# Macaron block: two mixture-of-experts layers around causal multi-head attention

A Trainium2 kernel in raw Bass, and a series of changes to it. Each change is traced through the code, then its result is given.

The kernel adds a half-weighted mixture-of-experts layer to `x`, then causal attention, then a second half-weighted expert layer, for four batches of 256 tokens. The expert work is cut into 128 units of four parts, and the PE, ACT and vector queues follow the same sequence: part `q` of unit `u`, then the router, attention and weight-preparation steps that `AFTER` lists for that part. PE computes products and transposes into PSUM, ACT evaluates functions and writes most high halves of split operands, the vector engine does most of the elementwise work and most low halves, GPSIMD does side jobs such as `p_lo`, and SP moves data. Two job banks alternate by job number, ordered by `job_filled`, `job_copied` and the two `job_drained` semaphores. The expert pipeline is ordered by counting semaphores such as `gu_done`, `h_ready`, `tr_done`, `ht_ready`, `dn_done` and `x_added`, and most units from `PLAIN` on run in hardware loops.

## The inputs

The reference program's inputs, by name, type and shape:

~~~text
L0_attn_x: float32 [4, 256, 256]
L0_attn_Wq: float32 [256, 256]
L0_attn_Wk: float32 [256, 16]
L0_attn_Wv: float32 [256, 16]
L0_attn_Wo: float32 [256, 256]
L0_attn_bo: float32 [256]
L0_ffn_gate_weight: float32 [32, 256]
L0_ffn_gate_up_proj: float32 [32, 192, 256]
L0_ffn_down_proj: float32 [32, 256, 96]
L0_ffn_similarity: float32 [32, 32]
~~~

## The kernel

This version passes the check below. Parts that the changes do not touch are left out, as marked.

~~~python
import concourse.bass as bass
from concourse import mybir
from contextlib import ExitStack
P = 128
B, T, C = 4, 256, 256
NT = B * T // P
BT = T // P
KC = C // P
E, F = 32, 96
TOP, PRIM = 8, 4
SEC = TOP - PRIM
H, D = 16, 16
HB = P // D
EG = 4
G = E // EG
GC = EG * 2 * F
HC = GC // 2
FC = EG * F // P
RB = GC // P
STEPS = RB // 2 + FC
BIG = -1.0e30
EPS = 1e-5
HP = H // 2
HG = 4
VC = 3 * D + 1
SHIFT = 8.0
SMS = H // 4 + H // 2
MOVES = 3 * (H // HB)
PHASE = G * BT
ALL = 2 * B * PHASE
GU_BANKS = 3
JOBS_OF = {"GW": 1, "LNc": 1, "R1a": 1, "R1t": 1, "R2a": 1, "R2b0": 1, "R2b1": 1, "QK": 2, "SMT": 1,
           "OU1": 1, "OU2": 1, "PREP": 1} | {f"PS{w}": 2 for w in range(HP)} | {f"SM{m}": 1 for m in range(SMS)}
SPLIT = ("GW", "LNc", "QK", "PREP", "SMT")
PARTS = 4
LN = (("LNa", 0), ("LNb", 3), ("LNc", 6))
ROUTE = (("R1a", 9), ("R1t", 12), ("R1b", 15), ("R1c", 18), ("R2a", 21), ("R2b0", 24), ("R2b1", 25), ("R2c", 27), ("R2d", 30))
SM_AT, PS_AT = 22, 45
ATTEND = ((("QK", 10),) + tuple((f"SM{m}", SM_AT + m) for m in range(SMS)) + (("SMT", SM_AT + SMS),)
          + tuple((f"PS{w}", PS_AT + PARTS * w) for w in range(HP)) + tuple((f"PV{w}", PS_AT + PARTS * w + 3) for w in range(HP))
          + tuple((f"OUn{i}", PS_AT + PARTS * 2 * (i + 1)) for i in range(H // HG))
          + (("OU1", PS_AT + PARTS * HP + 2), ("OU2", PS_AT + PARTS * HP + 5)))
AGAIN = PS_AT + PARTS * HP + 8
FIRST_ROUTER = {1: 4, 2: 36, 3: 92}
PREP_PARTS = (0, 1, 3)
def make_schedule():
    before = [("LNa", 0), ("GW", 0), ("LNb", 0), ("LNc", 0), ("R1a", 0), ("PREP", 0), ("R1t", 0), ("PREP", 1),
              ("R1b", 0), ("R1c", 0), ("PREP", 2), ("R2a", 0), ("PREP", 3), ("R2b0", 0), ("R2b1", 0), ("PREP", 4), ("R2c", 0),
              ("PREP", 5), ("R2d", 0)]
    after = {}
    for b, start in FIRST_ROUTER.items():
        for name, off in LN + ROUTE:
            after.setdefault(start + off, []).append((name, b))
    for b in range(B):
        start = PARTS * (PHASE * (b + 1) + 2) - 1
        for name, off in LN:
            after.setdefault(start + off, []).append((name, B + b))
            after.setdefault(start + AGAIN + off, []).append((name, 2 * B + b))
        for name, off in ATTEND:
            after.setdefault(start + off, []).append((name, b))
        for name, off in ROUTE:
            after.setdefault(start + AGAIN + off, []).append((name, B + b))
    per_slot = len(PREP_PARTS)
    for m in range(STEPS * (G - 1)):
        after.setdefault(PARTS * (m // per_slot) + PREP_PARTS[m % per_slot], []).append(("PREP", STEPS + m))
    return before, after
BEFORE, AFTER = make_schedule()
TANH_SLOTS = {part // PARTS for part in AFTER for name, _ in AFTER[part] if name[0:2] == "PS"}
PLAIN = (max(AFTER) // PARTS // BT + 1) * BT
ORDER = BEFORE + [step for part in sorted(AFTER) for step in AFTER[part]]
def buffer_users(names):
    users = [step for step in ORDER if step[0] in names]
    return dict(zip(users[1:], users))
WORK_BEFORE = buffer_users(("LNb", "LNc", "QK", "R2b0", "R2b1", "R2d", "OU1", "OU2"))
for partner, name in (("LNb", "LNc"), ("OU1", "OU2")):
    assert all(before[0] == partner for step, before in WORK_BEFORE.items() if step[0] == name)
for chain in (("LNa", "LNb", "LNc"), ("R1a", "R1t", "R1b", "R1c", "R2a", "R2b0", "R2b1", "R2c", "R2d")):
    assert all(before[0] == chain[chain.index(step[0]) - 1] for step, before in buffer_users(chain).items())
def number_jobs():
    job, copy, seq, jobs, copies, seen = {}, {}, {}, 0, 0, {}
    for step in ORDER:
        for i in range(JOBS_OF.get(step[0], 0)):
            job[step, i] = jobs
            jobs += 1
        if step[0] in SPLIT:
            copy[step] = copies
            copies += 1
        seq[step] = seen.get(step[0], 0)
        seen[step[0]] = seq[step] + 1
    return job, copy, seq
JOB, COPY, SEQ = number_jobs()
def phase_of(u):
    return u // PHASE % B, u % PHASE // BT, u % BT
def macaron(nc, x_in, wq, wk, wv, wo, bo, gate_w, gate_up, down, sim, out):
    f32, f32r, u32 = mybir.dt.float32, mybir.dt.float32r, mybir.dt.uint32
    bf16, f16 = mybir.dt.bfloat16, mybir.dt.float16
    ALU, ACT, AX = mybir.AluOpType, mybir.ActivationFunctionType, mybir.AxisListType.X
# ... lines 98 to 101 left out
    q_dram = nc.dram_tensor("q_dram", (B, 2, P, H // HB, T), f32, kind="Internal").ap()
    with ExitStack() as ctx:
        def sb(name, shape, dt, stack=ctx):
            return stack.enter_context(nc.sbuf_tensor(name, shape, dt))
        def sem(name):
            return ctx.enter_context(nc.semaphore(name))
# ... lines 108 to 164 left out
        def bank(name):
            return ctx.enter_context(nc.psum_tensor(name, [P, 512], f32))
# ... lines 167 to 177 left out
        ident_ready, consts_ready, attn_w_ready = sem("ident_ready"), sem("consts_ready"), sem("attn_w_ready")
        dve_chain = sem("dve_chain")
        job_filled = sem("job_filled")
        job_copied = sem("job_copied")
        job_drained = [sem("job_drained0"), sem("job_drained1")]
        var_ready, rstd_ready, xn_ready = sem("var_ready"), sem("rstd_ready"), sem("xn_ready")
        router_exp, onehot_ready, cw_ready = sem("router_exp"), sem("onehot_ready"), sem("cw_ready")
        p_hi_ready, p_ready, v_ready = sem("p_hi_ready"), sem("p_ready"), sem("v_ready")
        probs_used, pv_read = sem("probs_used"), sem("pv_read")
        gu_done, gate_done = sem("gu_done"), sem("gate_done")
        h_ready = sem("h_ready")
        tr_done, ht_hi_ready, ht_ready = sem("tr_done"), sem("ht_hi_ready"), sem("ht_ready")
        dn_done, x_added = sem("dn_done"), sem("x_added")
        block = ctx.enter_context(nc.Block())
        def base(b):
            return 64 * (b % 2)
        def filled(eng, step, i=0):
            eng.wait_ge(job_filled, JOB[step, i] + 1)
        def drained(eng, step, i=0):
            j = JOB[step, i]
            eng.wait_ge(job_drained[j % 2], j // 2 + 1)
        def job_bank(step, i=0):
            return job_banks[JOB[step, i] % 2][:, :]
        def drained_sem(step, i=0):
            return job_drained[JOB[step, i] % 2]
        def prep_parts(s, bank_):
            if s < RB // 2:
                return [(raw_gu[:, 2 * s + r, k * P:(k + 1) * P], bank_[:, (k * 2 + r) * P:(k * 2 + r + 1) * P])
                        for k in range(KC) for r in range(2)]
            j = s - RB // 2
            flat = raw_d[:, :, :, :].rearrange("p k e f -> p k (e f)")
            return [(flat[:, k, j * P:(j + 1) * P], bank_[:, k * P:(k + 1) * P]) for k in range(KC)]
        def prep_out(w_gu, w_d, s, bank_):
            g, s = s // STEPS, s % STEPS
            if s < RB // 2:
                return (w_gu[:, g, :, 2 * s * P:2 * (s + 1) * P],
                        bank_[:, 0:4 * P].rearrange("p (k n) -> p k n", k=KC))
            return w_d[:, g, s - RB // 2, :], bank_[:, 0:KC * P]
        def sm_chunk(m):
            return (0, 4 * m, 4, P) if m < H // 4 else (1, 2 * (m - H // 4), 2, T)
        def work_free(eng, me):
# ... lines 219 to 228 left out
            elif name == "QK":
                eng.wait_ge(q_out, 32 * (n + 1))
        def walk(part, step, plain_group, last):
            def slot(u, loop):
                for q in range(PARTS):
                    part(q, u, *phase_of(u), loop)
                    for name, n in AFTER.get(PARTS * u + q, ()):
                        step(name, n)
# ... lines 237 to 246 left out
                    u, g = u + BT, 1
                plain_group(u - g * BT, b, g)
                u += (G - g) * BT
            last()
        @block.sync
        def _(sp):
            for b in range(B):
                sp.dma_start(x[:, BT * b:BT * (b + 1), :], x_rows[:, BT * b:BT * (b + 1), :]).then_inc(x_loaded[b], 16)
                if b == 0:
                    sp.dma_start(raw_gu[:], gate_up_rows[0]).then_inc(gu_loaded, 16)
                    for k in range(KC):
                        sp.dma_start(raw_d[:, k], down_rows[0, k]).then_inc(d_loaded, 16)
            sp.dma_start(bo_row, bo.rearrange("(a c) -> a c", a=1)).then_inc(wo_loaded, 16)
            sp.dma_start(wo_sb[:], wo.rearrange("(k p) n -> p k n", p=P)).then_inc(wo_loaded, 16)
            sp.dma_start(probs[:, 0:KC * C].rearrange("p (k n) -> p k n", k=KC),
                         wq.rearrange("(k p) n -> p k n", p=P)).then_inc(raw_loaded, 16)
            raw_kv = probs[:, KC * C:KC * (C + 2 * D)].rearrange("p (k n) -> p k n", k=KC)
            sp.dma_start(raw_kv[:, :, 0:D], wk.rearrange("(k p) n -> p k n", p=P)).then_inc(raw_loaded, 16)
            sp.dma_start(raw_kv[:, :, D:2 * D], wv.rearrange("(k p) n -> p k n", p=P)).then_inc(raw_loaded, 16)
            for g in range(1, G):
                filled(sp, ("PREP", (g - 1) * STEPS + RB // 2 - 1))
                sp.dma_start(raw_gu[:], gate_up_rows[g]).then_inc(gu_loaded, 16)
                filled(sp, ("PREP", g * STEPS - 1))
                for k in range(KC):
                    sp.dma_start(raw_d[:, k], down_rows[g, k]).then_inc(d_loaded, 16)
            for b in range(B):
                drained(sp, ("QK", b), 0)
                if b == 0:
                    filled(sp, ("PREP", G * STEPS - 1))
                if b >= 2:
                    sp.wait_ge(probs_used, HP * (b - 1))
                for m, part in enumerate((q_hi, q_lo)):
                    sp.dma_start(q_dram[b, m].rearrange("p a t -> p (a t)"), part.bitcast(f32)).then_inc(q_out, 16)
                sp.wait_ge(q_out, 32 * (b + 1))
                for row, m in ((0, 0), (D, 1), (2 * D, 0)):
                    for blk in range(H // HB):
# ... lines 283 to 285 left out
                for m, part in enumerate((neg_hi, neg_lo)):
                    row = base(b) + 3 * D + m
                    sp.dma_start(qs[row:row + 1, :, :].bitcast(f32), part.bitcast(f32)).then_inc(max_moved, 16)
            for t in range(NT):
                b, i = t // BT, t % BT
                sp.wait_ge(x_added, PHASE * (B + b + 1) - BT + i + 1)
                sp.dma_start(out_rows[:, t, :], x[:, t, :]).then_inc(out_stored, 16)
            sp.wait_ge(out_stored, 16 * NT)
        @block.gpsimd
        def _(pool):
            steps = [0]
            def link(ins):
                steps[0] += 1
                ins.then_inc(pool_chain, 1)
                pool.wait_ge(pool_chain, steps[0])
            def rsqrt(n):
                pool.wait_ge(var_ready, n + 1)
                nc.gpsimd.tensor_tensor(rstd[:], var_eps[:], minus_half[:], ALU.pow).then_inc(rstd_ready, 1)
            nc.gpsimd.memset(sim_bd[:], 0.0).then_inc(sim_cleared, 1)
            link(nc.gpsimd.memset(ident[:], 0.0))
            link(nc.gpsimd.memset(minus_half[:], -0.5))
# ... lines 307 to 314 left out
            rsqrt(0)
            pool.wait_ge(sim_loaded, 16 * SEC)
            nc.gpsimd.affine_select(out=sim_bd[:], in_=sim_bd[:], compare_op=ALU.not_equal, fill=1.0,
                                    base=0, pattern=[[-1, P]], channel_multiplier=1).then_inc(consts_ready, 1)
# ... lines 319 to 326 left out
            link(nc.gpsimd.memset(ks[96:128, :].bitcast(f32), 1.0))
            pool.wait_ge(raw_loaded, 16 * 3)
            link(nc.gpsimd.memset(wk_hi[:].bitcast(f32), 0.0))
            link(nc.gpsimd.memset(wk_lo[:].bitcast(f32), 0.0))
# ... lines 331 to 345 left out
            def split_v(n):
                drained(pool, ("QK", n), 1)
                if n >= 2:
                    pool.wait_ge(probs_used, HP * (n - 1))
                a, b, c = (v3[:, n % 2, :, m * D:(m + 1) * D] for m in range(3))
                link(nc.gpsimd.tensor_copy(a, v_raw[:]))
                link(nc.gpsimd.tensor_tensor(v_raw[:], v_raw[:], a, ALU.subtract))
                link(nc.gpsimd.tensor_copy(b, v_raw[:]))
                nc.gpsimd.tensor_tensor(c, v_raw[:], b, ALU.subtract).then_inc(v_ready, 1)
            def rest_of_probs(m):
                pool.wait_ge(p_hi_ready, m + 1)
                if m >= 1:
                    pool.wait_ge(probs_used, m)
                nc.gpsimd.tensor_tensor(p_lo[:], probs[:], p_hi[:], ALU.subtract).then_inc(p_ready, 1)
            for name, n in ORDER[1:]:
                if name == "LNa":
                    rsqrt(SEQ[name, n])
                elif name[0:2] == "PS":
                    rest_of_probs(HP * n + int(name[2:]))
                elif name == "QK":
                    split_v(n)
        @block.scalar
        def _(act):
            def copy(out_, in_, scale=1.0):
                return nc.scalar.activation(out_, in_, ACT.Copy, scale=scale)
            act.dma_start(attn[0:E, 0, :], gate_w).then_inc(gate_loaded, 16)
            act.wait_ge(sim_cleared, 1)
            for n in range(SEC):
                act.dma_start(sim_bd[n * E:(n + 1) * E, n * E:(n + 1) * E], sim).then_inc(sim_loaded, 16)
            def step(name, n):
                me = (name, n)
                if name == "PREP":
                    filled(act, me)
                    o, i = prep_out(wgu_hi, wd_hi, n, job_bank(me))
                    copy(o, i).then_inc(job_copied, 1)
                elif name == "GW":
                    filled(act, me)
                    copy(gw_hi[:].rearrange("p k e -> p (k e)"), job_bank(me)[:, 0:KC * E]).then_inc(job_copied, 1)
                elif name == "LNc":
                    filled(act, me)
                    cols = slice(T * (n % B), T * (n % B + 1))
                    copy(xt_hi[:, :, cols], job_bank(me).rearrange("p (k n) -> p k n", k=KC)).then_inc(job_copied, 1)
                elif name == "R1a":
                    filled(act, me)
                    if n >= 1:
                        filled(act, ("R2b1", n - 1))
                    copy(logits_t, job_bank(me)[0:E, 0:T]).then_inc(drained_sem(me), 1)
                elif name == "R1t":
                    drained(act, me)
                    nc.scalar.activation(pr[:], pr[:], ACT.Exp).then_inc(router_exp, 1)
                elif name == "R2a":
                    filled(act, me)
                    copy(onehot_t[:], job_bank(me)[:, 0:P].bitcast(bf16).rearrange("p (i n) -> p i n", i=BT))\
                        .then_inc(drained_sem(me), 1)
                elif name == "QK":
                    filled(act, me, 0)
                    work_free(act, me)
                    copy(q_hi, job_bank(me, 0), scale=D ** -0.5).then_inc(job_copied, 1)
                elif name == "SMT":
                    filled(act, me)
                    if n >= 1:
                        act.wait_ge(max_moved, 32 * n)
                    nc.scalar.activation(neg_hi, job_bank(me)[0:H, 0:T], ACT.Copy, bias=SHIFT).then_inc(job_copied, 1)
                elif name[0:2] == "PS":
                    w = int(name[2:])
                    if n == 0 and w == 0:
                        act.wait_ge(attn_w_ready, 1)
                    for half, (lo, hi) in enumerate(((0, 2 * T), (2 * T, 3 * T))):
                        filled(act, me, half)
                        if half == 0 and HP * n + w >= 1:
                            act.wait_ge(p_ready, HP * n + w)
                        nc.scalar.activation(probs[:, lo:hi], job_bank(me, half)[:, 0:hi - lo], ACT.Exp)\
                            .then_inc(drained_sem(me, half), 1)
                    for half in range(2):
                        drained(act, me, half)
                    if HP * n + w >= 1:
                        act.wait_ge(probs_used, HP * n + w)
                    copy(p_hi[:], probs[:]).then_inc(p_hi_ready, 1)
                elif name == "OU1":
                    filled(act, me)
                    work_free(act, me)
                    copy(attn_t, job_bank(me).rearrange("p (i n) -> p i n", i=BT)).then_inc(drained_sem(me), 1)
            def gate(a, u, i, loop):
                act.wait_ge(gu_done, u * 2 + a + 1)
                if a == 0 and not (isinstance(u, int) and u < 2):
                    act.wait_ge(tr_done, u - 1)
                src = gu_banks[(2 * i + a) if loop else (2 * u + a) % GU_BANKS]
                gate_cols = src[:, 0:HC].rearrange("p (e n) -> p e n", e=2)[:, :, 0:F]
                if isinstance(u, int) and u in TANH_SLOTS:
                    nc.scalar.activation(h[:, i, 2 * a:2 * a + 2, :], gate_cols, ACT.Tanh, scale=0.5).then_inc(gate_done, 1)
                else:
                    nc.scalar.activation(h[:, i, 2 * a:2 * a + 2, :], gate_cols, ACT.Silu).then_inc(gate_done, 1)
            def keep_hi(u, i):
                act.wait_ge(tr_done, u + 1)
                if not (isinstance(u, int) and u < 2):
                    act.wait_ge(dn_done, u - 1)
                copy(ht_hi[:, i, :], tr_bank[:, 0:FC * P]).then_inc(ht_hi_ready, 1)
            def part(q, u, b, g, i, loop):
                if q < 2:
                    gate(q, u, i, loop)
                elif q == 2 and not (isinstance(u, int) and u < 1):
                    keep_hi(u - 1, 1 - i)
            def plain_group(u0, b, g0):
                with act.Fori(g0, G) as g:
                    for i in range(BT):
                        for q in range(PARTS):
                            part(q, g * BT + (u0 + i), b, g, i, True)
            walk(part, step, plain_group, lambda: keep_hi(ALL - 1, 1))
        @block.vector
        def _(dve):
            steps = [0]
            V = nc.vector
            def link(ins):
                steps[0] += 1
                ins.then_inc(dve_chain, 1)
                dve.wait_ge(dve_chain, steps[0])
            four = [P, BT, SEC, PRIM]
            def choose(n, b, oh, w8):
                link(V.tensor_reduce(best[:], cand[:], AX, ALU.max))
                link(V.tensor_tensor(pick[:], cand[:], best[:, :, :, None].to_broadcast(four), ALU.is_equal))
                link(V.tensor_tensor(pick[:], pick[:], rank[:, None, None, :].to_broadcast(four), ALU.mult))
                V.tensor_scalar(best[:], best[:], 0.5, None, ALU.is_ge)
                link(V.tensor_reduce(gain[:], pick[:], AX, ALU.max))
                V.tensor_tensor(moved[:], best[:], w8[:, :, PRIM:TOP], ALU.mult)
                link(V.tensor_tensor(pick[:], pick[:], gain[:, :, :, None].to_broadcast(four), ALU.is_equal))
                V.tensor_tensor(slot_w[:, :, PRIM:TOP], w8[:, :, PRIM:TOP], moved[:], ALU.subtract)
                link(V.tensor_tensor(pick[:], pick[:], moved[:, :, :, None].to_broadcast(four), ALU.mult))
                link(V.tensor_reduce(gain[:], pick[:].rearrange("p i j k -> p i k j"), AX, ALU.add))
                link(V.tensor_tensor(slot_w[:, :, 0:PRIM], w8[:, :, 0:PRIM], gain[:], ALU.add))
            def compare(me, i, oh):
                prod4 = prod.rearrange("p (j k e) -> p j k e", j=SEC, k=PRIM)
                rows = job_bank(me)[:, 0:P].rearrange("p (j e) -> p j e", j=SEC)
                V.tensor_tensor(prod4, rows[:, :, None, :].to_broadcast([P, SEC, PRIM, E]),
                                oh[:, i, None, 0:PRIM, :].to_broadcast([P, SEC, PRIM, E]), ALU.mult)\
                    .then_inc(drained_sem(me), 1)
                drained(dve, me)
                link(V.tensor_reduce(cand[:, i], prod4, AX, ALU.add))
            def step(name, n):
                me = (name, n)
                b, oh, w8 = n % B, onehot[:], top[:]
                if name == "PREP":
                    dve.wait_ge(job_copied, COPY[me] + 1)
                    o, i = prep_out(wgu_lo, wd_lo, n, job_bank(me))
                    o_hi, _ = prep_out(wgu_hi, wd_hi, n, job_bank(me))
                    V.tensor_tensor(o, i, o_hi.bitcast(f32), ALU.subtract).then_inc(drained_sem(me), 1)
                elif name == "GW":
                    dve.wait_ge(job_copied, COPY[me] + 1)
                    V.tensor_tensor(gw_lo[:].rearrange("p k e -> p (k e)"), job_bank(me)[:, 0:KC * E],
                                    gw_hi[:].rearrange("p k e -> p (k e)").bitcast(f32), ALU.subtract)\
                        .then_inc(drained_sem(me), 1)
                elif name == "LNa":
                    if n < B:
                        dve.wait_ge(x_loaded[b], 16)
                    elif n < 2 * B:
                        dve.wait_ge(x_added, PHASE * (b + 1))
                    else:
                        drained(dve, ("OU2", b))
# ... lines 503 to 507 left out
                    link(ins)
                    V.tensor_scalar(var_eps[:], mv[:, :, 1], EPS, None, ALU.add).then_inc(var_ready, 1)
                elif name == "LNb":
                    dve.wait_ge(rstd_ready, SEQ[me] + 1)
# ... lines 512 to 516 left out
                elif name == "LNc":
                    dve.wait_ge(job_copied, COPY[me] + 1)
                    cols = slice(T * b, T * (b + 1))
                    V.tensor_tensor(xt_lo[:, :, cols], job_bank(me).rearrange("p (k n) -> p k n", k=KC),
                                    xt_hi[:, :, cols].bitcast(f32), ALU.subtract).then_inc(drained_sem(me), 1)
                    drained(dve, me)
                elif name == "R1t":
                    filled(dve, me)
                    logits = job_bank(me)[:, 0:BT * E].rearrange("p (i e) -> p i e", i=BT)
                    link(V.tensor_reduce(pmax[:], logits, AX, ALU.max))
                    V.tensor_tensor(pr[:], logits, pmax[:, :, None].to_broadcast([P, BT, E]), ALU.subtract)\
                        .then_inc(drained_sem(me), 1)
                elif name == "R1b":
                    dve.wait_ge(router_exp, n + 1)
                    link(V.tensor_reduce(total[:], pr[:], AX, ALU.add))
                    link(V.reciprocal(total[:], total[:]))
                    link(V.tensor_tensor(pr[:], pr[:], total[:, :, None].to_broadcast([P, BT, E]), ALU.mult))
                    for i in range(BT):
                        ins = V.max(w8[:, i, :], pr[:, i, :])
                    link(ins)
                    for i in range(BT):
                        ins = V.max_index(top_i[:, i, :], w8[:, i, :], pr[:, i, :])
                    link(ins)
                    link(V.tensor_copy(top_f[:], top_i[:]))
                elif name == "R1c":
                    if n == 0:
                        dve.wait_ge(consts_ready, 1)
                    V.tensor_tensor(oh, top_f[:, :, :, None].to_broadcast([P, BT, TOP, E]),
                                    iota[:, None, None, :].to_broadcast([P, BT, TOP, E]), ALU.is_equal)\
                        .then_inc(onehot_ready, 1)
                    link(V.tensor_reduce(total[:], w8, AX, ALU.add))
                    link(V.tensor_scalar(total[:], total[:], 1e-12, None, ALU.max))
                    link(V.reciprocal(total[:], total[:]))
                    link(V.tensor_tensor(w8, w8, total[:, :, None].to_broadcast([P, BT, TOP]), ALU.mult))
                elif name[0:3] == "R2b":
                    filled(dve, me)
                    work_free(dve, me)
                    compare(me, int(name[3]), oh)
                elif name == "R2c":
# ... lines 556 to 563 left out
                elif name == "QK":
                    dve.wait_ge(job_copied, COPY[me] + 1)
                    V.scalar_tensor_tensor(q_lo, job_bank(me, 0), D ** -0.5, q_hi.bitcast(f32),
                                           ALU.mult, ALU.subtract).then_inc(drained_sem(me, 0), 1)
                    filled(dve, me, 1)
                    if n == 0:
# ... lines 570 to 572 left out
                    if n >= 2:
                        dve.wait_ge(probs_used, HP * (n - 1))
                    kv = job_bank(me, 1)
                    o = base(n)
                    link(V.tensor_copy(ks[o:o + 3 * D, :], kv[o:o + 3 * D, 0:T]))
                    low = slice(o + 2 * D, o + 3 * D)
                    V.tensor_tensor(ks[low, :], kv[low, 0:T], ks[low, :].bitcast(f32), ALU.subtract)
                    V.tensor_copy(v_raw[:], kv[:, T:T + BT * D].rearrange("p (i d) -> p i d", i=BT))\
                        .then_inc(drained_sem(me, 1), 1)
                elif name == "SMT":
                    dve.wait_ge(job_copied, COPY[me] + 1)
                    if n >= 1:
                        filled(dve, ("OU1", n - 1))
                    V.scalar_tensor_tensor(neg_lo, job_bank(me)[0:H, 0:T], SHIFT, neg_hi.bitcast(f32),
                                           ALU.add, ALU.subtract).then_inc(drained_sem(me), 1)
                elif name[0:2] == "SM":
                    i, hh, heads, _ = sm_chunk(int(name[2:]))
                    filled(dve, me)
                    V.tensor_reduce(neg_max[:, i, hh:hh + heads], job_bank(me).rearrange("p (a n) -> p a n", a=heads),
                                    AX, ALU.max, negate=True).then_inc(drained_sem(me), 1)
                elif name[0:3] == "OUn":
                    g = int(name[3])
                    dve.wait_ge(probs_used, HP * n + (g + 1) * HG // 2)
                    if g == 0:
                        dve.wait_ge(max_moved, 32 * (n + 1))
# ... lines 598 to 602 left out
                        .then_inc(pv_read, 1)
                elif name == "OU2":
                    filled(dve, me)
                    tiles = slice(BT * n, BT * (n + 1))
                    V.tensor_tensor(x[:, tiles, :], job_bank(me).rearrange("p (i c) -> p i c", i=BT), x[:, tiles, :],
                                    ALU.add).then_inc(drained_sem(me), 1)
            def weigh(a, u, b, g, i, loop):
                if isinstance(u, int) and u % PHASE == 0 and a == 0:
                    dve.wait_ge(cw_ready, u // PHASE + 1)
                dve.wait_ge(gate_done, u * 2 + a + 1)
                src = gu_banks[(2 * i + a) if loop else (2 * u + a) % GU_BANKS]
                if isinstance(u, int) and u in TANH_SLOTS:
                    gate_cols = src[:, 0:HC].rearrange("p (e n) -> p e n", e=2)[:, :, 0:F]
                    both = h[:, i, 2 * a:2 * a + 2, :]
                    link(V.scalar_tensor_tensor(both, both, 1.0, gate_cols, ALU.add, ALU.mult))
                for e in range(2 * a, 2 * a + 2):
                    up = src[:, (e % 2) * 2 * F + F:(e % 2 + 1) * 2 * F]
                    ins = V.scalar_tensor_tensor(h[:, i, e, :], h[:, i, e, :], cw[:, BT * b + i, bass.ds(g * EG + e, 1)],
                                                 up, ALU.mult, ALU.mult)
                ins.then_inc(h_ready, 1)
            def keep_lo(u, i):
                dve.wait_ge(ht_hi_ready, u + 1)
                if not (isinstance(u, int) and u < 2):
                    dve.wait_ge(dn_done, u - 1)
                V.tensor_tensor(ht_lo[:, i, :], tr_bank[:, 0:FC * P], ht_hi[:, i, :].bitcast(f32),
                                ALU.subtract).then_inc(ht_ready, 1)
            def add(u, t):
                half = 0.25 if isinstance(u, int) and u in TANH_SLOTS else 0.5
                dve.wait_ge(dn_done, u + 1)
                if not (isinstance(u, int) and u < 2):
                    dve.wait_ge(x_added, u - 1)
                V.scalar_tensor_tensor(x[:, t, :], dn_bank[:, 0:C], half, x[:, t, :], ALU.mult, ALU.add).then_inc(x_added, 1)
            def part(q, u, b, g, i, loop):
                if q < 2:
                    weigh(q, u, b, g, i, loop)
                elif q == 2 and not (isinstance(u, int) and u < 1):
                    keep_lo(u - 1, 1 - i)
                elif q == 3 and not (isinstance(u, int) and u < 2):
                    b2 = phase_of(u - 2)[0] if isinstance(u, int) else b
                    add(u - 2, BT * b2 + i)
            def plain_group(u0, b, g0):
                with dve.Fori(g0, G) as g:
                    for i in range(BT):
                        for q in range(PARTS):
                            part(q, g * BT + (u0 + i), b, g, i, True)
            def last():
                keep_lo(ALL - 1, 1)
                add(ALL - 2, NT - 2)
                add(ALL - 1, NT - 1)
            walk(part, step, plain_group, last)
        @block.tensor
        def _(pe):
            def mm(out_, lhs, rhs, start, stop, **kw):
                return nc.tensor.matmul(out_, lhs, rhs, start=start, stop=stop, **kw)
            def claim(step, i=0):
                j = JOB[step, i]
                if j >= 2:
                    pe.wait_ge(job_drained[j % 2], j // 2)
                return job_banks[j % 2][:, :]
            def split_product(out_, parts):
                for m, (lhs, rhs) in enumerate(parts):
                    ins = mm(out_, lhs, rhs, m == 0, m == len(parts) - 1)
                return ins
            def three(a_hi, a_lo, b_hi, b_lo):
                return [(a_lo, b_hi), (a_hi, b_lo), (a_hi, b_hi)]
            def step(name, n):
# ... lines 669 to 689 left out
                    dst = claim(me)
                    pe.wait_ge(xn_ready, SEQ[me] + 1)
                    for k in range(KC):
                        for i in range(BT):
                            ins = nc.tensor.transpose(dst[:, (k * BT + i) * P:(k * BT + i + 1) * P],
                                                      xn[:, i, k * P:(k + 1) * P], ident[:])
                    ins.then_inc(job_filled, 1)
                elif name == "R1a":
                    dst = claim(me)
                    drained(pe, ("LNc", n if n < B else n + B))
                    ins = split_product(dst[0:E, 0:T], [(w[:, k, :], a[:, k, cols]) for k in range(KC) for w, a in
                                                        ((gw_lo, xt_lo), (gw_lo, xt_hi), (gw_hi, xt_lo), (gw_hi, xt_hi))])
                    ins.then_inc(job_filled, 1)
                elif name == "R1t":
                    dst = claim(me)
                    drained(pe, ("R1a", n))
                    for i in range(BT):
                        ins = nc.tensor.transpose(dst[:, i * E:(i + 1) * E], logits_t[:, i * P:(i + 1) * P], ident[0:E, 0:E])
                    ins.then_inc(job_filled, 1)
                elif name == "R2a":
                    flipped = claim(me)[:, 0:P].bitcast(bf16)
                    if n == 0:
                        pe.wait_ge(consts_ready, 1)
                    pe.wait_ge(onehot_ready, n + 1)
                    for i in range(BT):
                        ins = nc.tensor.transpose(flipped[:, i * P:(i + 1) * P],
                                                  onehot[:, i, PRIM:TOP, :].rearrange("p k e -> p (k e)"), ident_b[:])
                    ins.then_inc(job_filled, 1)
                elif name[0:3] == "R2b":
                    dst = claim(me)
                    drained(pe, ("R2a", n))
                    mm(dst[:, 0:P], onehot_t[:, int(name[3]), :], sim_bd[:], True, True).then_inc(job_filled, 1)
                elif name == "QK":
                    dst = claim(me, 0)
# ... lines 724 to 783 left out
            def scores(n, w):
# ... lines 785 to 791 left out
                mm(dst[:, :, 0:P], hide_k[:], diagonal, True, False, skip_group_check=True)
                mm(dst, ks[rows, 0:P], qs[rows, heads, :], False, True, skip_group_check=True).then_inc(job_filled, 1)
                dst = claim(me, 1)[:, 0:2 * P].rearrange("p (a n) -> p a n", a=2)
                mm(dst, hide_k[:], diagonal, True, False, skip_group_check=True)
                mm(dst, ks[rows, P:T], qs[rows, heads, P:T], False, True, skip_group_check=True).then_inc(job_filled, 1)
            def times_v(n, w):
                pe.wait_ge(p_ready, HP * n + w + 1)
                if w == 0:
                    pe.wait_ge(v_ready, n + 1)
                if 2 * w % HG == 0 and HP * n + w > 0:
                    pe.wait_ge(pv_read, (HP * n + w) * 2 // HG)
                v = [v3[:, n % 2, i, :] for i in range(BT)]
                for a in range(2):
                    hh = (2 * w + a) % HG
                    blocks = ((0, a * T, 0), (1, a * T + P, 0), (1, 2 * T + a * P, 1))
                    for i, at, keys in blocks:
                        mm(pv[:, i, hh, :], p_hi[:, at:at + P], v[keys], keys == 0, False)
                        ins = mm(pv[:, i, hh, :], p_lo[:, at:at + P], v[keys], False, i == keys)
                ins.then_inc(probs_used, 1)
            def gate_up_products(a, u, b, g, i, loop):
                if a == 0 and isinstance(u, int) and u % PHASE == 0:
# ... lines 813 to 818 left out
                if loop:
                    if isinstance(u, int) and u == PLAIN:
                        pe.wait_ge(h_ready, 2 * u)
                    pe.wait_ge(h_ready, u * 2 + (a - GU_BANKS))
                    dst = gu_banks[2 * i + a]
                else:
                    if 2 * u + a >= GU_BANKS:
                        pe.wait_ge(h_ready, 2 * u + a - GU_BANKS + 1)
                    dst = gu_banks[(2 * u + a) % GU_BANKS]
                ac = slice(a * HC, (a + 1) * HC)
# ... lines 829 to 831 left out
            def transpose_h(u, i):
                pe.wait_ge(h_ready, u * 2 + 2)
                if not (isinstance(u, int) and u < 1):
                    pe.wait_ge(ht_ready, u)
                flat = h[:, i].rearrange("p e f -> p (e f)")
                for j in range(FC):
                    ins = nc.tensor.transpose(tr_bank[:, j * P:(j + 1) * P], flat[:, j * P:(j + 1) * P], ident[:])
                ins.then_inc(tr_done, 1)
            def down_products(u, g, i):
                if isinstance(u, int) and u < PHASE and i == 0:
                    for s in range(RB // 2, STEPS):
                        drained(pe, ("PREP", STEPS * g + s))
                pe.wait_ge(ht_ready, u + 1)
                if not (isinstance(u, int) and u < 1):
                    pe.wait_ge(x_added, u)
                ins = split_product(dn_bank[:, 0:C], [p_ for j in range(FC) for p_ in
                                                      three(ht_hi[:, i, j * P:(j + 1) * P], ht_lo[:, i, j * P:(j + 1) * P],
                                                            wd_hi[:, g, j, :], wd_lo[:, g, j, :])])
                ins.then_inc(dn_done, 1)
            def part(q, u, b, g, i, loop):
                if q < 2:
                    gate_up_products(q, u, b, g, i, loop)
                elif q == 2 and not (isinstance(u, int) and u < 1):
                    transpose_h(u - 1, 1 - i)
                elif q == 3 and not (isinstance(u, int) and u < 2):
                    down_products(u - 2, phase_of(u - 2)[1] if isinstance(u, int) else g - 1, i)
            def plain_group(u0, b, g0):
                if u0 + g0 * BT == PLAIN:
                    pe.wait_ge(h_ready, 2 * PLAIN)
                with pe.Fori(g0, G) as g:
                    for i in range(BT):
                        for q in range(PARTS):
                            part(q, g * BT + (u0 + i), b, g, i, True)
            def last():
                transpose_h(ALL - 1, 1)
                down_products(ALL - 2, G - 1, 0)
                down_products(ALL - 1, G - 1, 1)
            walk(part, step, plain_group, last)
_INS = ["L0_attn_x", "L0_attn_Wq", "L0_attn_Wk", "L0_attn_Wv", "L0_attn_Wo", "L0_attn_bo",
        "L0_ffn_gate_weight", "L0_ffn_gate_up_proj", "L0_ffn_down_proj", "L0_ffn_similarity"]
def kernel(**inputs):
# ... lines 873 to 878 left out
    for name in _INS:
        a = _np.ascontiguousarray(inputs[name])
        arrays[f"in_{name}"] = a
        args.append(nc.dram_tensor(f"in_{name}", a.shape, _mybir.dt.from_np(a.dtype), kind="ExternalInput").ap())
    args.append(nc.dram_tensor("out_x", (B, T, C), _mybir.dt.float32, kind="ExternalOutput").ap())
# ... lines 884 to 887 left out
~~~

## The check

Each version is built for the chip and then run in the instruction-level simulator with its race detector on. The run must end, and the outputs must be finite and agree with the reference within bounds. A version can fail by a data race (a PSUM bank conflict among them), a semaphore race, a deadlock, NaN or inf, wrong values, a read of memory that it has not written, or a refusal by the build. The simulator fills memory that was never written with NaN and refuses most reads of bytes that still belong to an earlier tile.

## Change 1, to the kernel above

~~~diff
--- before.py
+++ after.py
@@ -65,7 +65,6 @@
         after.setdefault(PARTS * (m // per_slot) + PREP_PARTS[m % per_slot], []).append(("PREP", STEPS + m))
     return before, after
 BEFORE, AFTER = make_schedule()
-TANH_SLOTS = {part // PARTS for part in AFTER for name, _ in AFTER[part] if name[0:2] == "PS"}
 PLAIN = (max(AFTER) // PARTS // BT + 1) * BT
 ORDER = BEFORE + [step for part in sorted(AFTER) for step in AFTER[part]]
 def buffer_users(names):
@@ -184,8 +183,8 @@
         router_exp, onehot_ready, cw_ready = sem("router_exp"), sem("onehot_ready"), sem("cw_ready")
         p_hi_ready, p_ready, v_ready = sem("p_hi_ready"), sem("p_ready"), sem("v_ready")
         probs_used, pv_read = sem("probs_used"), sem("pv_read")
-        gu_done, gate_done = sem("gu_done"), sem("gate_done")
-        h_ready = sem("h_ready")
+        gu_done, tanh_done = sem("gu_done"), sem("tanh_done")
+        silu_done, h_ready = sem("silu_done"), sem("h_ready")
         tr_done, ht_hi_ready, ht_ready = sem("tr_done"), sem("ht_hi_ready"), sem("ht_ready")
         dn_done, x_added = sem("dn_done"), sem("x_added")
         block = ctx.enter_context(nc.Block())
@@ -352,16 +351,9 @@
                 link(nc.gpsimd.tensor_tensor(v_raw[:], v_raw[:], a, ALU.subtract))
                 link(nc.gpsimd.tensor_copy(b, v_raw[:]))
                 nc.gpsimd.tensor_tensor(c, v_raw[:], b, ALU.subtract).then_inc(v_ready, 1)
-            def rest_of_probs(m):
-                pool.wait_ge(p_hi_ready, m + 1)
-                if m >= 1:
-                    pool.wait_ge(probs_used, m)
-                nc.gpsimd.tensor_tensor(p_lo[:], probs[:], p_hi[:], ALU.subtract).then_inc(p_ready, 1)
             for name, n in ORDER[1:]:
                 if name == "LNa":
                     rsqrt(SEQ[name, n])
-                elif name[0:2] == "PS":
-                    rest_of_probs(HP * n + int(name[2:]))
                 elif name == "QK":
                     split_v(n)
         @block.scalar
@@ -431,10 +423,7 @@
                     act.wait_ge(tr_done, u - 1)
                 src = gu_banks[(2 * i + a) if loop else (2 * u + a) % GU_BANKS]
                 gate_cols = src[:, 0:HC].rearrange("p (e n) -> p e n", e=2)[:, :, 0:F]
-                if isinstance(u, int) and u in TANH_SLOTS:
-                    nc.scalar.activation(h[:, i, 2 * a:2 * a + 2, :], gate_cols, ACT.Tanh, scale=0.5).then_inc(gate_done, 1)
-                else:
-                    nc.scalar.activation(h[:, i, 2 * a:2 * a + 2, :], gate_cols, ACT.Silu).then_inc(gate_done, 1)
+                nc.scalar.activation(h[:, i, 2 * a:2 * a + 2, :], gate_cols, ACT.Tanh, scale=0.5).then_inc(tanh_done, 1)
             def keep_hi(u, i):
                 act.wait_ge(tr_done, u + 1)
                 if not (isinstance(u, int) and u < 2):
@@ -585,6 +574,11 @@
                         filled(dve, ("OU1", n - 1))
                     V.scalar_tensor_tensor(neg_lo, job_bank(me)[0:H, 0:T], SHIFT, neg_hi.bitcast(f32),
                                            ALU.add, ALU.subtract).then_inc(drained_sem(me), 1)
+                elif name[0:2] == "PS":
+                    dve.wait_ge(p_hi_ready, HP * n + int(name[2:]) + 1)
+                    if HP * n + int(name[2:]) >= 1:
+                        dve.wait_ge(probs_used, HP * n + int(name[2:]))
+                    V.tensor_tensor(p_lo[:], probs[:], p_hi[:], ALU.subtract).then_inc(p_ready, 1)
                 elif name[0:2] == "SM":
                     i, hh, heads, _ = sm_chunk(int(name[2:]))
                     filled(dve, me)
@@ -609,12 +603,12 @@
             def weigh(a, u, b, g, i, loop):
                 if isinstance(u, int) and u % PHASE == 0 and a == 0:
                     dve.wait_ge(cw_ready, u // PHASE + 1)
-                dve.wait_ge(gate_done, u * 2 + a + 1)
+                dve.wait_ge(tanh_done, u * 2 + a + 1)
                 src = gu_banks[(2 * i + a) if loop else (2 * u + a) % GU_BANKS]
-                if isinstance(u, int) and u in TANH_SLOTS:
-                    gate_cols = src[:, 0:HC].rearrange("p (e n) -> p e n", e=2)[:, :, 0:F]
-                    both = h[:, i, 2 * a:2 * a + 2, :]
-                    link(V.scalar_tensor_tensor(both, both, 1.0, gate_cols, ALU.add, ALU.mult))
+                gate_cols = src[:, 0:HC].rearrange("p (e n) -> p e n", e=2)[:, :, 0:F]
+                both = h[:, i, 2 * a:2 * a + 2, :]
+                V.scalar_tensor_tensor(both, both, 1.0, gate_cols, ALU.add, ALU.mult).then_inc(silu_done, 1)
+                dve.wait_ge(silu_done, u * 2 + a + 1)
                 for e in range(2 * a, 2 * a + 2):
                     up = src[:, (e % 2) * 2 * F + F:(e % 2 + 1) * 2 * F]
                     ins = V.scalar_tensor_tensor(h[:, i, e, :], h[:, i, e, :], cw[:, BT * b + i, bass.ds(g * EG + e, 1)],
@@ -627,11 +621,10 @@
                 V.tensor_tensor(ht_lo[:, i, :], tr_bank[:, 0:FC * P], ht_hi[:, i, :].bitcast(f32),
                                 ALU.subtract).then_inc(ht_ready, 1)
             def add(u, t):
-                half = 0.25 if isinstance(u, int) and u in TANH_SLOTS else 0.5
                 dve.wait_ge(dn_done, u + 1)
                 if not (isinstance(u, int) and u < 2):
                     dve.wait_ge(x_added, u - 1)
-                V.scalar_tensor_tensor(x[:, t, :], dn_bank[:, 0:C], half, x[:, t, :], ALU.mult, ALU.add).then_inc(x_added, 1)
+                V.scalar_tensor_tensor(x[:, t, :], dn_bank[:, 0:C], 0.25, x[:, t, :], ALU.mult, ALU.add).then_inc(x_added, 1)
             def part(q, u, b, g, i, loop):
                 if q < 2:
                     weigh(q, u, b, g, i, loop)
~~~

The change computes every gate with `ACT.Tanh` and a vector step counted by `silu_done`, scales every `add` by 0.25, and moves the `p_lo` subtraction from the GPSIMD queue to the vector queue. Two things are to be checked: whether `weigh` hands on twice the silu in every unit, looped ones included, and whether the vector queue's wait on `p_hi_ready` never holds up work that ACT or PE needs first.

ACT's `gate` writes tanh of half the gate into `h[:, i, 2 * a:2 * a + 2, :]` and raises `tanh_done` once per half unit. `weigh` waits for `u * 2 + a + 1` and forms `(both + 1.0) * gate_cols` from the bank that `gate` picked by the same expression, looped or not. Silu is 0.5·g·(1 + tanh(g/2)), so this is twice the silu. `silu_done` also rises once per half, so `u * 2 + a + 1` names exactly this step. The Trainium skill's VectorE page says queue order alone does not make that read safe; this wait does. Every `add` then applies 0.25.

The vector's `PS` w waits for `p_hi_ready` at HP·n+w+1, raised by ACT in the same step, and `probs_used` at HP·n+w, raised by `PV` w−1 one part earlier (for w = 0, by the previous batch's `PV7`). `claim` asks only for drains of earlier jobs. `transpose_h(u - 1)` needs `h_ready` 2u, from unit u−1, and `down_products(u - 2)` needs `ht_ready` u−1, also from unit u−1. These waits point backwards in the shared sequence, or at ACT's work in the same step, which waits for nothing that the vector queue does in that step or later, so no circle forms.

Verdict: it passes the check.

Result: the version passed the check.

## Change 2, on top of change 1

~~~diff
--- before.py
+++ after.py
@@ -351,9 +351,16 @@
                 link(nc.gpsimd.tensor_tensor(v_raw[:], v_raw[:], a, ALU.subtract))
                 link(nc.gpsimd.tensor_copy(b, v_raw[:]))
                 nc.gpsimd.tensor_tensor(c, v_raw[:], b, ALU.subtract).then_inc(v_ready, 1)
+            def rest_of_probs(m):
+                pool.wait_ge(p_hi_ready, m + 1)
+                if m >= 1:
+                    pool.wait_ge(probs_used, m)
+                nc.gpsimd.tensor_tensor(p_lo[:], probs[:], p_hi[:], ALU.subtract).then_inc(p_ready, 1)
             for name, n in ORDER[1:]:
                 if name == "LNa":
                     rsqrt(SEQ[name, n])
+                elif name[0:2] == "PS":
+                    rest_of_probs(HP * n + int(name[2:]))
                 elif name == "QK":
                     split_v(n)
         @block.scalar
~~~

The change defines `rest_of_probs` on the GPSIMD queue and calls it at each `PS` step, while the vector queue keeps its own `PS` branch. Two things are to be checked: whether `p_ready` reaches each value that `times_v` and ACT wait for only when that step's `p_lo` is complete, and whether all writes of `p_lo` are ordered against each other and against the matmuls that read it.

For step m = `HP * n + w`, the vector branch and `rest_of_probs(m)` each end in `.then_inc(p_ready, 1)`, so `p_ready` gains two per `PS` step. `times_v` waits for m+1 and ACT for `HP * n + w`, counts made for one increment per step. Step 0 alone brings `p_ready` to 2, which already satisfies the wait of `times_v` for step 1 before step 1's `p_lo` exists.

Both subtractions write all of `p_lo[:]`. At m = 0 each waits only for `p_hi_ready` at 1, raised by ACT's one copy into `p_hi`; the `probs_used` wait begins at m = 1. The vector subtraction raises `p_ready`, and neither wait in `rest_of_probs` names it. One increment therefore releases two engines onto the same bytes with no edge between their writes: a data race.

This pair is met first, because both writes of step 0 are released before `p_ready` can run ahead. The doubled count would harm a chip too, since step 1's matmuls could read step 0's `p_lo`.

Verdict: it fails with a data race.

Result: the version failed with a data race.

~~~text
RaceCondition: Single-core race (core 0)
WRITE(p_lo) without proper synchronization with prior op WRITE(p_lo) which is DVE instruction #452, but this WRITE is only synchronized with DVE instructions through #450.
Prior Instruction I-2693 : DVE TensorTensor wait:S[p_hi_ready]>=1 out=[dt.float16@p_lo_set:[[768, 128], [1, 768]]] in=[dt.float32@probs_set:[[768, 128], [1, 768]], dt.float16@p_hi_set:[[768, 128], [1, 768]]] op=AluOpType.subtract  update:S[p_ready]++1
Current Instruction I-272 :  PL TensorTensor wait:S[p_hi_ready]>=1 out=[dt.float16@p_lo_set:[[768, 128], [1, 768]]] in=[dt.float32@probs_set:[[768, 128], [1, 768]], dt.float16@p_hi_set:[[768, 128], [1, 768]]] op=AluOpType.subtract  update:S[p_ready]++1
~~~

## Change 3, on top of change 1

~~~diff
--- before.py
+++ after.py
@@ -517,16 +517,15 @@
                         .then_inc(drained_sem(me), 1)
                 elif name == "R1b":
                     dve.wait_ge(router_exp, n + 1)
-                    link(V.tensor_reduce(total[:], pr[:], AX, ALU.add))
-                    link(V.reciprocal(total[:], total[:]))
-                    link(V.tensor_tensor(pr[:], pr[:], total[:, :, None].to_broadcast([P, BT, E]), ALU.mult))
                     for i in range(BT):
                         ins = V.max(w8[:, i, :], pr[:, i, :])
                     link(ins)
                     for i in range(BT):
                         ins = V.max_index(top_i[:, i, :], w8[:, i, :], pr[:, i, :])
                     link(ins)
+                    V.tensor_reduce(total[:], pr[:], AX, ALU.add)
                     link(V.tensor_copy(top_f[:], top_i[:]))
+                    link(V.reciprocal(total[:], total[:]))
                 elif name == "R1c":
                     if n == 0:
                         dve.wait_ge(consts_ready, 1)
~~~

The change drops the scaling of `pr` in `R1b`, takes the top eight from the unscaled exponentials, and computes `total` and its reciprocal around the copy to `top_f`. Two things are to be checked: whether `w8` leaves `R1c` with the same normalised weights as before, and whether the reciprocal reads `total` only after the `tensor_reduce`, which carries no `link` of its own, has finished.

`R1t` subtracts `pmax` and ACT takes the exponential, so every entry of `pr` is positive and the largest is exp(0). The removed multiply scaled one token's 32 entries by a single positive factor, which leaves their order alone. `V.max` and `V.max_index` both read the same unscaled `pr`, so values and indices match. After its one-hot write, `R1c` runs `V.tensor_reduce(total[:], w8, AX, ALU.add)`, which overwrites `total`, and then divides `w8` by that sum, where the factor cancels. The sum of the top eight was at least 8/32 and is now about 1 or more, so the floor `1e-12` acts in neither form.

Between `V.tensor_reduce(total[:], pr[:], AX, ALU.add)` and the reciprocal stands `link(V.tensor_copy(top_f[:], top_i[:]))`. The queue waits for that copy's `dve_chain` increment, and the copy is younger than the reduce in a strict FIFO. The Trainium skill's VectorE page says that one intervening vector operation removes the stale read. `choose` orders `best` in the same manner, across `link(V.tensor_reduce(gain[:], pick[:], AX, ALU.max))`.

Verdict: it passes the check.

Result: the version passed the check.

## Change 4, to the kernel above

~~~diff
--- before.py
+++ after.py
@@ -35,19 +35,18 @@
 PARTS = 4
 LN = (("LNa", 0), ("LNb", 3), ("LNc", 6))
 ROUTE = (("R1a", 9), ("R1t", 12), ("R1b", 15), ("R1c", 18), ("R2a", 21), ("R2b0", 24), ("R2b1", 25), ("R2c", 27), ("R2d", 30))
-SM_AT, PS_AT = 22, 45
-ATTEND = ((("QK", 10),) + tuple((f"SM{m}", SM_AT + m) for m in range(SMS)) + (("SMT", SM_AT + SMS),)
-          + tuple((f"PS{w}", PS_AT + PARTS * w) for w in range(HP)) + tuple((f"PV{w}", PS_AT + PARTS * w + 3) for w in range(HP))
+SM_AT, SM_EVERY, PS_AT = 22, 2, 57
+ATTEND = ((("QK", 10),) + tuple((f"SM{m}", SM_AT + SM_EVERY * m) for m in range(SMS)) + (("SMT", SM_AT + SM_EVERY * SMS),)
+          + tuple((f"PV{w}", PS_AT + PARTS * (w + 1)) for w in range(HP)) + tuple((f"PS{w}", PS_AT + PARTS * w) for w in range(HP))
           + tuple((f"OUn{i}", PS_AT + PARTS * 2 * (i + 1)) for i in range(H // HG))
           + (("OU1", PS_AT + PARTS * HP + 2), ("OU2", PS_AT + PARTS * HP + 5)))
 AGAIN = PS_AT + PARTS * HP + 8
 FIRST_ROUTER = {1: 4, 2: 36, 3: 92}
 PREP_PARTS = (0, 1, 3)
 def make_schedule():
-    before = [("LNa", 0), ("GW", 0), ("LNb", 0), ("LNc", 0), ("R1a", 0), ("PREP", 0), ("R1t", 0), ("PREP", 1),
-              ("R1b", 0), ("R1c", 0), ("PREP", 2), ("R2a", 0), ("PREP", 3), ("R2b0", 0), ("R2b1", 0), ("PREP", 4), ("R2c", 0),
-              ("PREP", 5), ("R2d", 0)]
-    after = {}
+    before = [("LNa", 0), ("GW", 0), ("LNb", 0), ("LNc", 0), ("R1a", 0), ("R1t", 0), ("R1b", 0), ("PREP", 0),
+              ("R1c", 0), ("R2a", 0), ("R2b0", 0), ("R2b1", 0), ("PREP", 1), ("R2c", 0), ("PREP", 2), ("R2d", 0)]
+    after = {0: [("PREP", 3), ("PREP", 4)], 1: [("PREP", 5)]}
     for b, start in FIRST_ROUTER.items():
         for name, off in LN + ROUTE:
             after.setdefault(start + off, []).append((name, b))
@@ -253,6 +252,9 @@
             for b in range(B):
                 sp.dma_start(x[:, BT * b:BT * (b + 1), :], x_rows[:, BT * b:BT * (b + 1), :]).then_inc(x_loaded[b], 16)
                 if b == 0:
+                    sp.wait_ge(sim_cleared, 1)
+                    for n in range(SEC):
+                        sp.dma_start(sim_bd[n * E:(n + 1) * E, n * E:(n + 1) * E], sim).then_inc(sim_loaded, 16)
                     sp.dma_start(raw_gu[:], gate_up_rows[0]).then_inc(gu_loaded, 16)
                     for k in range(KC):
                         sp.dma_start(raw_d[:, k], down_rows[0, k]).then_inc(d_loaded, 16)
@@ -369,9 +371,6 @@
             def copy(out_, in_, scale=1.0):
                 return nc.scalar.activation(out_, in_, ACT.Copy, scale=scale)
             act.dma_start(attn[0:E, 0, :], gate_w).then_inc(gate_loaded, 16)
-            act.wait_ge(sim_cleared, 1)
-            for n in range(SEC):
-                act.dma_start(sim_bd[n * E:(n + 1) * E, n * E:(n + 1) * E], sim).then_inc(sim_loaded, 16)
             def step(name, n):
                 me = (name, n)
                 if name == "PREP":
@@ -528,22 +527,24 @@
                         .then_inc(drained_sem(me), 1)
                 elif name == "R1b":
                     dve.wait_ge(router_exp, n + 1)
-                    link(V.tensor_reduce(total[:], pr[:], AX, ALU.add))
-                    link(V.reciprocal(total[:], total[:]))
-                    link(V.tensor_tensor(pr[:], pr[:], total[:, :, None].to_broadcast([P, BT, E]), ALU.mult))
                     for i in range(BT):
                         ins = V.max(w8[:, i, :], pr[:, i, :])
                     link(ins)
                     for i in range(BT):
                         ins = V.max_index(top_i[:, i, :], w8[:, i, :], pr[:, i, :])
                     link(ins)
+                    V.tensor_reduce(total[:], pr[:], AX, ALU.add)
                     link(V.tensor_copy(top_f[:], top_i[:]))
+                    link(V.reciprocal(total[:], total[:]))
                 elif name == "R1c":
                     if n == 0:
                         dve.wait_ge(consts_ready, 1)
-                    V.tensor_tensor(oh, top_f[:, :, :, None].to_broadcast([P, BT, TOP, E]),
-                                    iota[:, None, None, :].to_broadcast([P, BT, TOP, E]), ALU.is_equal)\
-                        .then_inc(onehot_ready, 1)
+                    for part_ in (slice(PRIM, TOP), slice(0, PRIM)):
+                        ins = V.tensor_tensor(oh[:, :, part_], top_f[:, :, part_, None].to_broadcast([P, BT, PRIM, E]),
+                                              iota[:, None, None, :].to_broadcast([P, BT, PRIM, E]), ALU.is_equal)
+                        if part_.start == PRIM:
+                            ins.then_inc(onehot_ready, 1)
+                    link(V.tensor_tensor(w8, w8, total[:, :, None].to_broadcast([P, BT, TOP]), ALU.mult))
                     link(V.tensor_reduce(total[:], w8, AX, ALU.add))
                     link(V.tensor_scalar(total[:], total[:], 1e-12, None, ALU.max))
                     link(V.reciprocal(total[:], total[:]))
@@ -631,7 +632,7 @@
                 dve.wait_ge(dn_done, u + 1)
                 if not (isinstance(u, int) and u < 2):
                     dve.wait_ge(x_added, u - 1)
-                V.scalar_tensor_tensor(x[:, t, :], dn_bank[:, 0:C], half, x[:, t, :], ALU.mult, ALU.add).then_inc(x_added, 1)
+                V.scalar_tensor_tensor(x[:, t, :], dn_bank[:, 0:C], 0.25, x[:, t, :], ALU.mult, ALU.add).then_inc(x_added, 1)
             def part(q, u, b, g, i, loop):
                 if q < 2:
                     weigh(q, u, b, g, i, loop)
~~~

The change respaces the attention steps, reorders the first `PREP` steps, issues the `sim_bd` loads from SP, moves the router's scaling onto `w8`, splits the one-hot write, and fixes the factor in `add` at 0.25. Two things are to be checked: whether `PREP` steps 3 to 5 are drained before `down_products` reads their weights, and whether 0.25 matches the scale of `h` in every unit.

`RB // 2` is 3 and `STEPS` is 6. `down_products` for unit 0 runs at unit 2, `q == 3`, which is part 11; with `u < PHASE and i == 0` it waits on `drained` for `PREP` 3, 4 and 5. The new `after` places 3 and 4 at part 0 and 5 at part 1, and `JOB` numbers them from the same `ORDER`. Their drains come before the weights are read.

`PS` w stands at start + 57 + 4w with start = 71 + 64b, so `TANH_SLOTS` holds units 32+16b to 39+16b, 32 of the 128. Only there does `gate` use `ACT.Tanh` and `weigh` form `(both + 1.0) * gate_cols`, giving `h` twice the silu. In the other 96 units, looped ones included, `gate` writes `ACT.Silu` and `h` carries the silu once.

`add` still computes `half` as 0.25 or 0.5, but its instruction now holds the literal 0.25. Units 0 to 15, batch 0's whole first expert layer, enter `x` at half the weight they should have, as do units 72 to 79. Attention then works on the wrong `x`, and the output is wrong.

Verdict: it gives wrong values.

Result: the version gave wrong values.

~~~text
output 0 (4, 256, 256): relative error 4.809e-01 (under 2e-2 is asked for); farthest at (0, 13, 50): -11.809605598449707 for 0.4852128028869629
~~~
